# A change to a kernel

A Trainium2 kernel in raw Bass. Each change is traced through the code before it is run; then its result is given, and at the end why.

## The inputs

From the reference program:

~~~python
kernel_name = 'mk_conv_preact_d2_conv_nhwc64_81653b'
_drawn_inputs = setup_inputs
def setup_inputs(seed: int = 0):
    np.random.seed(seed)
    _w = jnp.asarray
    def _rec_inputs():
        import jax
        import jax.numpy as jnp
        _gk = jax.random.key(seed)
        x = -0.000125 + 0.9999 * jax.random.normal(jax.random.fold_in(_gk, 1), (8, 256, 256, 64), jnp.float32)
        return x
    x = _rec_inputs()
    def _L0_conv_setup():
        import jax, jax.numpy as jnp
        import numpy as np
        B, H, W, C = (8, 256, 256, 64)
        M1, M2 = (32, 32)
        SCALE = 1.0 / (C * C)
        def _compl_mul2d(inp, weights):
            return jnp.einsum('bxyi,ioxy->bxyo', inp, weights)
        key = jax.random.key(seed)
        ku, k1, k2, k3, k4 = jax.random.split(key, 5)
        u = jax.random.normal(ku, (B, H, W, C), dtype=jnp.float32)
        wshape = (C, C, M1, M2)
        w_pos_r = SCALE * jax.random.normal(k1, wshape, dtype=jnp.float32)
        w_pos_i = SCALE * jax.random.normal(k2, wshape, dtype=jnp.float32)
        w_neg_r = SCALE * jax.random.normal(k3, wshape, dtype=jnp.float32)
        w_neg_i = SCALE * jax.random.normal(k4, wshape, dtype=jnp.float32)
        return {'u': u, 'w_pos_r': w_pos_r, 'w_pos_i': w_pos_i, 'w_neg_r': w_neg_r, 'w_neg_i': w_neg_i}
    _L0_conv_all = _L0_conv_setup()
    _L0_conv_in = {k: v for k, v in _L0_conv_all.items() if k in ('w_pos_r', 'w_pos_i', 'w_neg_r', 'w_neg_i', )}
    del _L0_conv_all
    def _L1_conv_setup():
        import jax, jax.numpy as jnp
        import numpy as np
        from jax import lax
        N, H, W, C_IN = (16, 112, 112, 64)
        C_OUT, KSIZE, STRIDE, PAD = (64, 3, 1, 1)
        key = jax.random.key(seed)
        kx, kw = jax.random.split(key)
        x = jax.random.normal(kx, (N, H, W, C_IN), dtype=jnp.float32)
        fan_in = KSIZE * KSIZE * C_IN
        fan_out = KSIZE * KSIZE * C_OUT
        std = np.sqrt(2.0 / (fan_in + fan_out)).astype(np.float32)
        kernels = jax.random.normal(kw, (C_OUT, KSIZE, KSIZE, C_IN), dtype=jnp.float32) * std
        return {'x': x, 'kernels': kernels, 'mode': 0}
    _L1_conv_all = _L1_conv_setup()
    _L1_conv_in = {k: v for k, v in _L1_conv_all.items() if k in ('kernels', )}
    del _L1_conv_all
    return {
        "x": x,
        "L0_conv_w_pos_r": _L0_conv_in["w_pos_r"],
        "L0_conv_w_pos_i": _L0_conv_in["w_pos_i"],
        "L0_conv_w_neg_r": _L0_conv_in["w_neg_r"],
        "L0_conv_w_neg_i": _L0_conv_in["w_neg_i"],
        "L1_conv_kernels": _L1_conv_in["kernels"],
    }
def setup_inputs(seed=0):
    import zlib
    import numpy as np
    out = dict(_drawn_inputs(seed))
    spreads = {}
    factors = {'L0_conv_w_pos_r': 64.0,
     'L0_conv_w_pos_i': 64.0,
     'L0_conv_w_neg_r': 64.0,
     'L0_conv_w_neg_i': 64.0}
    for name, (base, spread) in spreads.items():
        noise = np.random.default_rng([zlib.crc32(name.encode()), seed]).standard_normal(out[name].shape)
        drawn = base * np.exp(spread * noise) if base else spread * noise
        out[name] = jnp.asarray(drawn.astype(out[name].dtype))
    for name, factor in factors.items():
        out[name] = (out[name] * factor).astype(out[name].dtype)
    return out
~~~

## The kernel

This version passes the check below. Parts that the changes do not touch are left out, as marked.

~~~python
import numpy as np
import concourse.bass as bass
from concourse import mybir
from contextlib import ExitStack
F32 = mybir.dt.float32
F32R = mybir.dt.float32r
F16 = mybir.dt.float16
ALU = mybir.AluOpType
ACT = mybir.ActivationFunctionType
AX = mybir.AxisListType
P = 128
B, H, W, C = 8, 256, 256, 64
NKX, NKY = 64, 32
NPIX = H * W
GRP = 2
NORM = float(GRP * NPIX)
EPS = 1e-5
RC = 16
CPI = H // RC
NCH = B * CPI
GIVEN = 1
KC = 4
MC = KC * NKY
WSCALE = 8192.0
CW = {}
# ... lines 26 to 30 left out
NCONST = _at
def constants():
    cst = np.zeros((P, NCONST), np.float64)
    def put(name, a):
        cst[:, CW[name][0]:CW[name][1]] = np.asarray(a).reshape(P, -1)
# ... lines 36 to 55 left out
    same = (k % C) // GRP == (m % C) // GRP
# ... lines 57 to 64 left out
    def __init__(self, eng, sem, before, steps):
        self.eng, self.sem, self.before, self.steps, self.n = eng, sem, before, steps, 0
    def __call__(self, ins):
        self.n += 1
        ins.then_inc(self.sem, 1)
        self.eng.wait_ge(self.sem, self.before + self.n)
    def end(self):
        assert self.n == self.steps, self.n
def program(nc, x, w_pos_r, w_pos_i, w_neg_r, w_neg_i, ker, cst_in, out):
    modes_x = nc.dram_tensor("modes_x", [B, P, NKX * NKY], F32, kind="Internal").ap()
    modes_o = nc.dram_tensor("modes_o", [3, B, NKX, NKY * C], F32, kind="Internal").ap()
    with ExitStack() as ctx:
        sb = lambda name, shape, dt=F32: ctx.enter_context(nc.sbuf_tensor(name, shape, dt))
        sem = lambda name: ctx.enter_context(nc.semaphore(name))
        ps = ctx.enter_context(nc.psum_tensor("ps", [P, 8, 512], F32))
# ... lines 80 to 91 left out
        with ExitStack() as ctx_am:
            room = ctx_am.enter_context(nc.sbuf_tensor("room", [P, 2 * C * MC], F32))
            w_first = [ctx_am.enter_context(nc.semaphore(f"w_in{u}")) for u in range(2)]
# ... lines 95 to 97 left out
def setup(nc, cst_in, ker, ps, cst, con, ones, halves, taps, w_sq, fi_hi, fi_lo):
    with ExitStack() as ctx:
        kw = ctx.enter_context(nc.sbuf_tensor("kw", [C, 9, 2, C], F32))
        w_part = ctx.enter_context(nc.sbuf_tensor("w_part", [P, 1], F32))
        w_junk = ctx.enter_context(nc.sbuf_tensor("w_junk", [P, 3 * 4 * C], F32))
        raw = ctx.enter_context(nc.sbuf_tensor("raw_taps", [P, 3, 4 * C], F32))
        sem = lambda name: ctx.enter_context(nc.semaphore(name))
        consts_in, kernels_in, filled, turned, squared, summed, split = map(
            sem, ("consts_in", "kernels_in", "filled", "turned", "w_squared", "w_summed", "fi_split"))
        block = ctx.enter_context(nc.Block())
        @block.sync
        def _(sync):
            sync.dma_start(cst[:, :], cst_in).then_inc(consts_in, 16)
            for r in range(2):
                sync.dma_start(kw[:, :, r, :], ker.rearrange("o y x i -> o (y x) i")).then_inc(kernels_in, 16)
        @block.tensor
        def _(pe):
            pe.wait_ge(consts_in, 16)
            pe.wait_ge(kernels_in, 32)
            ident64 = con("ident")[0:C, 0:C]
            for tap in range(9):
                last = nc.tensor.transpose(ps[:, tap // 8, (tap % 8) * C:(tap % 8 + 1) * C],
                                           kw[:, tap, :, :].rearrange("o r i -> o (r i)"), ident64)
            last.then_inc(turned, 1)
            pe.wait_ge(squared, 1)
            pe.wait_ge(filled, 2)
            nc.tensor.matmul(ps[:, 2, 0:1], halves[:, :], w_part[:, :], start=True, stop=True).then_inc(summed, 1)
        @block.vector
        def _(dve):
# ... lines 127 to 150 left out
            nc.vector.scalar_tensor_tensor(part(2), raw[:, 1, :], 0.5, raw[:, 0, :], ALU.mult, ALU.add)
            nc.vector.scalar_tensor_tensor(part(3), raw[:, 1, :], 0.5, raw[:, 0, :], ALU.mult, ALU.subtract)
            dve.wait_ge(consts_in, 16)
            nc.vector.tensor_copy(fi_hi[:, :], con("fi")).then_inc(split, 1)
            dve.wait_ge(split, 1)
            nc.vector.tensor_tensor(fi_lo[:, :], con("fi"), fi_hi[:, :].bitcast(F32), ALU.subtract)
            dve.wait_ge(summed, 1)
            nc.vector.tensor_copy(w_sq[:, :], ps[:, 2, 0:1])
def weight_chunks(w_pair):
    return [w.rearrange("i o (m k) y -> m i o (k y)", k=KC) for w in w_pair]
def phase_a(nc, x, w_pos, modes_x, ps, con, con_in, ident, ones, mean0, dev0, room, w_first):
    NX = 8
    CB = 4
    CG = 16
    KB = 8
    NTR, NHG, NKB = C // CB, C // CG, NKY // KB
    FIRST = 2
    POOL_ADDS = (4, 6, 9, 11, 14)
    DVE_SUMS = tuple(n for n in range(CPI) if n != FIRST and n not in POOL_ADDS)
    NDS, NPA = len(DVE_SUMS), len(POOL_ADDS)
    HDFT_AT = (1, 3, 6, 9)
    TURN_AT = (10, 11, 12, 13)
    SUMS_AT = 15
    RED_AT = 1
    x_v = x.rearrange("b (n r) (p j) c -> (b n) p r (j c)", r=RC, j=2)
    with ExitStack() as ctx:
        sb = lambda name, shape, dt=F32: ctx.enter_context(nc.sbuf_tensor(name, shape, dt))
        sem = lambda name: ctx.enter_context(nc.semaphore(name))
# ... lines 179 to 200 left out
        STATS = 6
# ... lines 202 to 204 left out
        def _(sync):
            def load(n, u):
                for half in (slice(0, RC // 2), slice(RC // 2, RC)):
                    sync.dma_start(xt[:, u, half, :], x_v[n][:, half]).then_inc(x_in[u], 16)
            for u in range(NX):
                load(u, u)
# ... lines 211 to 222 left out
        def _(pe):
            def over_h(b, q):
                pe.wait_ge(gh_even, b * (NTR // 2) + NTR // 2)
                pe.wait_ge(gh_odd, b * (NTR // 2) + NTR // 2)
                pe.wait_ge(xh_evac, b * NHG + (q + 1))
                pe.wait_ge(xc_ready, b + GIVEN)
                for n, (g, f) in enumerate(((0, 0), (0, 1), (1, 0), (1, 1))):
                    lo = 64 * g + 32 * f
                    last = nc.tensor.matmul(ps[:, 6 + q % 2, :], fh[:, g, f, :],
                                            gh[:, CG * q:CG * (q + 1), lo:lo + NKY], start=(n == 0), stop=(n == 3))
                last.then_inc(hdft_done, 1)
            def turn_modes(b, q):
                pe.wait_ge(xh_evac, b * NHG + (NHG + 2))
                pe.wait_ge(xc_evac, b * NKB + (q + 1))
                for i in range(KB // 2):
                    ky = KB * q + 2 * i
                    last = nc.tensor.transpose(ps[:, 2 + q % 2, i * P:(i + 1) * P],
                                               xh[:, ky:ky + 2, :].rearrange("p y c -> p (y c)"), ident)
                last.then_inc(mode_turned, 1)
            def sums(b):
                pe.wait_ge(xc_evac, b * NKB + (NKB + 2))
                pe.wait_ge(red_ready, b + 1 + GIVEN)
                nc.tensor.matmul(ps[:, 6, 0:1], red4[:, :, :, :].rearrange("p a g e -> p (a g e)"),
                                 ones[:, 0:1], start=True, stop=True)
                nc.tensor.matmul(ps[:, 6, 1:2], con("pair_re"), xc[:, 0, 0:1],
                                 start=True, stop=True).then_inc(sums_done, 1)
            def rest(b, n):
                if n in HDFT_AT:
                    over_h(b, HDFT_AT.index(n))
                if n in TURN_AT:
                    turn_modes(b, TURN_AT.index(n))
                if n == SUMS_AT:
                    sums(b)
            def image(b, first=False):
                for n in range(CPI):
# ... lines 258 to 264 left out
                    last.then_inc(dft_done, 1)
                    if not first:
                        rest(b - 1, n)
                pe.wait_ge(dft_evac, b * CPI + (CPI + 2))
# ... lines 269 to 280 left out
        def _(act):
            def take_modes(b, q):
                if q == 0:
                    act.wait_ge(xc_stored, b * 16 + 16)
                act.wait_ge(mode_turned, b * NKB + (q + 1) + GIVEN)
                bank = ps[:, 2 + q % 2, :].rearrange("p (y f k) -> p f k y", y=KB // 2, f=2)
                for f in range(2):
                    for e in range(2):
                        last = nc.scalar.activation(xc[C * f:C * f + C, :, KB * q + e:KB * (q + 1):2],
                                                    bank[C * e:C * e + C, f, :, :], ACT.Copy)
                last.then_inc(xc_evac, 1)
            def image(b, first=False):
                for n in range(CPI):
# ... lines 294 to 297 left out
                    elif n in POOL_ADDS:
                        act.wait_ge(sq_pool_added, b * NPA + POOL_ADDS.index(n) + GIVEN)
                        to = sq[:, 2, :]
                    else:
                        k = DVE_SUMS.index(n)
                        if not first or k >= 2:
                            act.wait_ge(sq_summed, b * NDS + (k - 1) + GIVEN)
                        to = sq[:, k % 2, :]
                    nc.scalar.activation(to, xt[:, n % NX, :, :].rearrange("p r e -> p (r e)"),
                                         ACT.Square).then_inc(sq_done, 1)
                    if not first and n - 1 in TURN_AT:
                        take_modes(b - 1, TURN_AT.index(n - 1))
                act.wait_ge(hdft_done, b * NHG + GIVEN)
                for q in range(0, NTR, 2):
                    act.wait_ge(turned, b * NTR + (q + 1) + GIVEN)
                    nc.scalar.activation(gh[:, CB * q:CB * (q + 1), :].rearrange("p c k -> p (c k)"),
                                         ps[:, 2 + q % 4, :], ACT.Copy).then_inc(gh_even, 1)
            image(0, first=True)
            with act.Fori(1, B) as b:
# ... lines 317 to 325 left out
        def _(dve):
            def sum_chunk(b, n):
                if n in DVE_SUMS:
                    k = DVE_SUMS.index(n)
                    dve.wait_ge(sq_done, b * CPI + (n + 1))
                    if k == 0:
                        dve.wait_ge(totalled, b + GIVEN)
                    nc.vector.tensor_reduce(red[:, k, :], sq[:, k % 2, :].rearrange("p (m g e) -> p g m e", g=C // GRP, e=GRP),
                                            AX.XY, ALU.add).then_inc(sq_summed, 1)
            def sum_acc(b):
                dve.wait_ge(sq_pool_added, b * NPA + NPA + GIVEN)
                nc.vector.tensor_reduce(red[:, NDS, :], acc[:, :].rearrange("p (m g e) -> p g m e", g=C // GRP, e=GRP),
                                        AX.XY, ALU.add).then_inc(acc_summed, 1)
            def group(b):
                dve.wait_ge(acc_summed, b + 1 + GIVEN)
                dve.wait_ge(sq_summed, b * NDS + NDS + GIVEN)
                dve.wait_ge(sums_done, b + GIVEN)
                nc.vector.tensor_reduce(tot[:, :], red[:, :, :].rearrange("p n g -> p g n"), AX.X, ALU.add).then_inc(totalled, 1)
                dve.wait_ge(totalled, b + 1 + GIVEN)
                for a in range(2):
                    last = nc.vector.tensor_copy(red4[:, a, :, :], tot[:, :].unsqueeze(2).broadcast_to([P, C // GRP, GRP]))
                last.then_inc(red_ready, 1)
            def take_h(b, q):
                if q == 0:
                    dve.wait_ge(mode_turned, b * NKB + GIVEN)
                dve.wait_ge(hdft_done, b * NHG + (q + 1) + GIVEN)
                nc.vector.tensor_copy(xh[:, :, CG * q:CG * (q + 1)],
                                      ps[:, 6 + q % 2, :].rearrange("p (c y) -> p y c", c=CG)).then_inc(xh_evac, 1)
            def stats(b):
                dve.wait_ge(sums_done, b + 1 + GIVEN)
                step = Chain(dve, stats_step, b * STATS, STATS)
                step(nc.vector.tensor_copy(tmp[:, 0:2], ps[:, 6, 0:2]))
                step(nc.vector.tensor_scalar(mean0[:, bass.ds(b, 1)], tmp[:, 1:2], 1.0 / NORM, None, ALU.mult))
                step(nc.vector.tensor_tensor(tmp[:, 2:3], tmp[:, 1:2], mean0[:, bass.ds(b, 1)], ALU.mult))
                step(nc.vector.tensor_tensor(dev0[:, bass.ds(b, 1)], tmp[:, 0:1], tmp[:, 2:3], ALU.subtract))
                step(nc.vector.tensor_scalar(tmp[:, 3:4], mean0[:, bass.ds(b, 1)], float(-NPIX), None, ALU.mult))
                step(nc.vector.tensor_tensor(xc[0:C, 0, 0:1], xc[0:C, 0, 0:1], tmp[0:C, 3:4], ALU.add))
                step.end()
                nc.vector.memset(tmp[:, 2:3], 0.0).then_inc(xc_ready, 1)
            def rest(b, n):
                if n == RED_AT:
                    sum_acc(b)
                    group(b)
                if n - 1 in HDFT_AT:
                    take_h(b, HDFT_AT.index(n - 1))
            def image(b, first=False):
                dve.wait_ge(turned, b * NTR + GIVEN)
                for n in range(CPI):
                    dve.wait_ge(dft_done, b * CPI + (n + 1))
                    nc.vector.tensor_copy(gw[:, :, 8 * n:8 * n + 8],
                                          ps[:, n % 2, :].rearrange("p (r c) -> p c r", c=C)).then_inc(dft_evac, 1)
                    if not first:
                        rest(b - 1, n)
                    if 1 <= n:
# ... lines 380 to 385 left out
                sum_chunk(b, CPI - 1)
                if not first:
                    stats(b - 1)
            for i, (s, given) in enumerate(((dft_evac, 2), (xh_evac, 2), (xc_evac, 2), (sq_summed, GIVEN),
                                            (sq_pool_added, GIVEN), (acc_summed, GIVEN), (totalled, GIVEN),
                                            (hdft_done, GIVEN), (turned, GIVEN), (sums_done, GIVEN), (mode_turned, GIVEN),
# ... lines 392 to 398 left out
            stats(B - 1)
        @block.gpsimd
        def _(pool):
            def adds(b):
                for k, n in enumerate(POOL_ADDS):
                    pool.wait_ge(sq_done, b * CPI + (n + 1))
                    pool.wait_ge(sq_pool_added, b * NPA + k + GIVEN)
                    nc.gpsimd.tensor_tensor(acc[:, :], acc[:, :], sq[:, 2, :], ALU.add).then_inc(sq_pool_added, 1)
            def store(b):
                pool.wait_ge(xc_ready, b + 1 + GIVEN)
                pool.dma_start(modes_x[b], xc[:, :, :].rearrange("p k y -> p (k y)")).then_inc(xc_stored, 16)
            pool.dma_start(seed[:, :], con_in).then_inc(xc_stored, 16)
            adds(0)
            with pool.Fori(1, B) as b:
                adds(b)
                store(b - 1)
            store(B - 1)
            pool.wait_ge(xc_stored, B * 16 + 16)
def phase_m(nc, w_pos, w_neg, modes_x, modes_o, ps, con, con_in, dev0, room, w_first):
    NM = NKX // KC
    NW = 4
    TQ = 4
    KT = NKY // TQ
    with ExitStack() as ctx:
        sb = lambda name, shape, dt=F32: ctx.enter_context(nc.sbuf_tensor(name, shape, dt))
        sem = lambda name: ctx.enter_context(nc.semaphore(name))
        wt_first = room[:, :].rearrange("p (u o m) -> p u o m", u=2, o=C)
        wt_rest = sb("m_w", [P, NW - 2, C, MC])
        wt = lambda u: wt_first[:, u] if u < 2 else wt_rest[:, u - 2]
        xs = sb("m_x", [P, 2, B, MC])
        st = sb("m_s", [P, 2, MC, 4 * B])
# ... lines 430 to 441 left out
        HALF = NM // 2
        @block.sync
        def _(sync):
            def load_w(sign, m_half, u):
                sync.dma_start(wt(u)[0:C, :, :], w_v[sign][0][m_half]).then_inc(w_in[u], 16)
            def load_x(m, u):
                sync.dma_start(xs[:, u, :, :], xs_v[m]).then_inc(xs_in[u], 16)
            def multiplied(n):
                sync.wait_ge(o_done, n * KC + (KC + GIVEN))
            for u in range(NW):
                if u < 2:
                    load_x(u, u)
                else:
                    load_w(0, u, u)
            for u in range(NW):
# ... lines 457 to 511 left out
        def _(act):
# ... lines 513 to 518 left out
            def load_w(sign, m_half, w):
                act.dma_start(wt(w)[C:P, :, :], w_v[sign][1][m_half]).then_inc(w_in[w], 16)
            def chunk(t, w, then=None):
                u = w % 2
                act.wait_ge(o_stored[u], t * 128 + (w // 2 * 64 + 16))
                for k in range(KC):
                    act.wait_ge(o_done, t * (NW * KC) + (KC * w + k + 1 + KC) + GIVEN)
                    nc.scalar.activation(ot[:, u, k, :], ps[:, KC * u + k, :], ACT.Copy).then_inc(o_evac, 1)
                if then is not None:
                    load_w(*then, w)
                act.wait_ge(o_evac, t * (NW * KC) + (KC * w + KC + 8))
                for tq in range(TQ):
                    act.dma_start(o_v[t * NW + w, tq], ot[32 * tq:32 * tq + 3 * B, u, :, :]).then_inc(o_stored[u], 16)
# ... lines 532 to 540 left out
def phase_b(nc, x, out, modes_x, modes_o, ps, con, con_in, ident, ones, halves, taps, w_sq, mean0, dev0, fi_hi, fi_lo):
    RB = 8
    NB = H // RB
    NBLK = B * NB
    OB = 2
    NY = H // 4
    NG = B * NY
    NXC = H // RC
    XU = 3
    RING = 16
    ZW = W + 2
    PH = P
    PARTS = (2, 3, 0, 1)
    NP = len(PARTS)
    NV = NP - 1
    NOT = NKY // 8
    NHB = 8
    NTB = 2 * NHB
    CT = C // (2 * NHB)
    HH = H // 2
    NF = 3
    Y0, S0, CV = 0, 2, 4
    x_v = x.rearrange("b (n r) (p j) c -> b n p j r c", r=RC, j=2)
    out_v = out.rearrange("b (n r) (p j) c -> b n p r (j c)", r=RB, j=2)
    with ExitStack() as ctx:
        sb = lambda name, shape, dt=F32: ctx.enter_context(nc.sbuf_tensor(name, shape, dt))
        sem = lambda name: ctx.enter_context(nc.semaphore(name))
        om = sb("b_om", [P, 2, NKY, C])
        xm = sb("b_xm", [P, NKX, NKY])
        oc = sb("b_oc", [P, NKX, NKY])
        sc = sb("b_sc", [P, 56])
        th = sb("b_th", [P, H, C], F32R)
        yb = sb("b_yb", [P, 2, 2, ZW])
        vb = sb("b_vb", [P, 4, 2, NP, PH])
        xt = sb("b_xt", [P, XU, 2, RC, C])
        zh = sb("b_zh", [P, RING, NP, PH], F16)
        zl = sb("b_zl", [P, RING, NP, PH], F16)
        wh = [sb(f"b_wh{i}", [P, NP, 4, C], F16) for i in range(2)]
        wl = [sb(f"b_wl{i}", [P, NP, 4, C], F16) for i in range(2)]
        wc = sb("b_wc", [P, 2, C])
        m1 = sb("b_m1", [P, RB * C])
        diag = sb("b_diag", [P, C])
        seed = sb("b_seed", [1, OB, 8])
        mrow = [sb(f"b_mrow{i}", [P, C]) for i in range(2)]
        ob = sb("b_ob", [P, OB, RB, 2 * C])
        col = {n: sc[:, i:i + 1] for i, n in enumerate(
            ("a_rest", "a_ky0", "a_mirror", "a_dc", "part", "dc", "mean", "mean_d", "var", "sd", "sigma",
             "w1", "w2", "fro", "froot", "f", "sigma_f",
             "rstd0", "rstd1", "inv_f0", "inv_f1", "neg_inv_f0", "neg_inv_f1"))}
        of = lambda name, bn: col[f"{name}{bn % 2}"]
        om_in, xm_in = sem("om_in"), sem("xm_in")
        x_in = [sem(f"bx_in{u}") for u in range(XU)]
        oc_turned, oc_evac = sem("oc_turned"), sem("oc_evac")
        part_ready, group_done, var_ready, sd_ready = map(sem, ("part_ready", "group_done", "b_var_ready", "sd_ready"))
        sig_done, fro_ready, froot_ready = map(sem, ("sig_done", "fro_ready", "froot_ready"))
        mean_ready, mrow_done, om_fixed, next_ready = map(sem, ("mean_ready", "mrow_done", "om_fixed", "next_ready"))
        f_ready, next_wh_ready = sem("f_ready"), sem("next_wh_ready")
        t_done, t_hi, t_lo = map(sem, ("t_done", "t_hi", "t_lo"))
        y_done, y_evac, v_sum, v_diff = map(sem, ("y_done", "y_evac", "v_sum", "v_diff"))
        m1_evac, m1_ready = sem("m1_evac"), sem("m1_ready")
        z_hi, z_lo, conv_done, out_evac = map(sem, ("z_hi", "z_lo", "conv_done", "out_evac"))
        out_stored = [sem(f"out_stored{u}") for u in range(OB)]
        bstep, cleared = sem("bstep"), sem("cleared")
        block = ctx.enter_context(nc.Block())
        YG = 8
        YE = 2
        SLOT = 4
        CG = NP + 1
        STEPS = 36
        banks_at = lambda k: [g for g in (2 * k + NF, 2 * k + NF + 1) if g < NG]
        TB0 = 6
        t_slot = lambda bn, hf, q: q % TB0 if bn == 0 and hf == 0 else q % 2
        LOAD_XM, LOAD_OM, TURN = (4, 6), (8, 9, 10, 11), (12, 13)
        GROUP, NORMS, ROOTS, HIGH_W = 17, 18, 19, 27
        PIECES_AT = (14, 15, 16, 17, 18, 19, 28, 29)
        T_LATER = 19
        def t_bank_at(k):
            b, kb = divmod(k, NB)
            if kb < NHB:
                return b, 1, kb
            if T_LATER <= kb < T_LATER + NHB and b + 1 < B:
                return b + 1, 0, kb - T_LATER
            return None
        def next_image_at(k, whens):
            b, kb = divmod(k, NB)
            return whens.index(kb) if b + 1 < B and kb in whens else None
        @block.sync
        def _(sync):
            def load_x(m):
                for j in range(2):
                    sync.dma_start(xt[:, m % XU, j, :, :], x_v[m // NXC, m % NXC][:, j]).then_inc(x_in[m % XU], 16)
# ... lines 632 to 645 left out
        def _(pe):
            def turn_modes(bn, q):
                if q == 0:
                    pe.wait_ge(om_in, bn * 64 + 64)
                    pe.wait_ge(t_lo, bn * NTB + GIVEN)
                if q >= 2:
                    pe.wait_ge(oc_evac, bn * NOT + (q - 1))
                for i in range(4):
                    ky = 8 * q + 2 * i
                    last = nc.tensor.transpose(ps[:, S0 + q % 2, i * P:(i + 1) * P],
                                               om[:, 0, ky:ky + 2, :].rearrange("p y c -> p (y c)"), ident)
                last.then_inc(oc_turned, 1)
            def group_sums(bn):
                pe.wait_ge(part_ready, bn + 1 + GIVEN)
                nc.tensor.matmul(ps[:, S0, 0:1], con("pair_all"), col["part"], start=True, stop=True)
                nc.tensor.matmul(ps[:, S0, 1:2], con("pair_re"), col["dc"], start=True, stop=True).then_inc(group_done, 1)
            def norm_sums(bn):
                pe.wait_ge(var_ready, bn + 1)
                nc.tensor.matmul(ps[:, S0, 2:3], halves[:, :], col["var"], start=True, stop=True).then_inc(sig_done, 1)
                pe.wait_ge(mean_ready, bn + 1)
                nc.tensor.matmul(ps[:, S0 + 1, 0:C], ones[:, :], diag[:, :], start=True, stop=True).then_inc(mrow_done, 1)
            def t_bank(bn, hf, q):
                if hf == 0 and q == 0:
                    pe.wait_ge(om_fixed, bn + 1)
                    pe.wait_ge(fro_ready, bn + 1)
                first = bn == 0 and hf == 0
                if first and q >= TB0:
                    pe.wait_ge(t_lo, q - TB0 + 1 + GIVEN)
                if not first and (hf == 1 or q >= 2):
                    pe.wait_ge(t_lo, bn * NTB + (hf * NHB + q - 1) + GIVEN)
                for i in range(CT):
                    for half in range(2):
                        c = CT * q + i + half * (C // 2)
                        last = nc.tensor.matmul(ps[64 * half:64 * half + 64, S0 + t_slot(bn, hf, q), i * HH:(i + 1) * HH],
                                                om[:, :, :, c].rearrange("p f y -> p (f y)"), con("eh")[:, hf * HH:(hf + 1) * HH],
                                                start=True, stop=True)
                last.then_inc(t_done, 1)
            def y_bank(g):
                b, n = divmod(g, NY)
                m = g // 4
                if g % 4 == 0:
                    pe.wait_ge(x_in[m % XU], m // XU * 32 + 32)
                if n % (NY // 2) == 0:
                    pe.wait_ge(t_lo, b * NTB + (NHB + n // (NY // 2) * NHB) + GIVEN)
                pe.wait_ge(y_evac, g + 1)
                pe.wait_ge(v_sum, g - 1 + SLOT)
                bank = Y0 + g % 2
                for k in range(2):
                    r = (g % 4) * 4 + 2 * k
                    for jj in range(2):
                        j = 1 - jj
                        nc.tensor.matmul(ps[:, bank, k * W + jj * P:k * W + (jj + 1) * P],
                                         xt[:, m % XU, j, r:r + 2, :].rearrange("p r c -> p (r c)"), ident, is_transpose=True,
                                         start=(k == 0 and jj == 0), stop=False, skip_group_check=True)
                for k in range(2):
                    r = 4 * n + 2 * k
                    for f in (fi_hi, fi_lo):
                        last = nc.tensor.matmul(ps[:, bank, k * W:(k + 1) * W],
                                                th[:, r:r + 2, :].rearrange("p r c -> p (r c)"), f[:, :],
                                                start=False, stop=(f is fi_lo and k == 1), skip_group_check=True)
                last.then_inc(y_done, 1)
            def product(k, i):
                b, kb = divmod(k, NB)
                first_block, last_block = kb == 0, kb == NB - 1
                if i == 0:
                    pe.wait_ge(z_lo, 2 * k + (2 if last_block else 3) + SLOT)
                    if first_block:
                        pe.wait_ge(next_ready, b + 1)
                    pe.wait_ge(m1_evac, k + GIVEN)
                else:
                    pe.wait_ge(out_evac, k * NV + i)
                pairs = range(4 * kb - (0 if first_block else 1), 4 * kb + (4 if last_block else 5))
                pairs = sorted(pairs, key=lambda q: not 4 * kb <= q < 4 * kb + 4)
                part = PARTS[i]
                n, total = 0, 3 * len(pairs)
# ... lines 721 to 734 left out
            norm_sums(0)
            for q in range(NHB):
                t_bank(0, 0, q)
            for g in range(NF):
                y_bank(g)
            for k in range(NBLK):
# ... lines 741 to 743 left out
                for i in range(NP):
                    product(k, i)
                    if i == 1:
                        turn = next_image_at(k, TURN)
                        if turn is not None:
                            for q in range(NOT // 2):
                                turn_modes(b + 1, NOT // 2 * turn + q)
                        if next_image_at(k, (GROUP,)) is not None:
                            group_sums(b + 1)
                        if next_image_at(k, (NORMS,)) is not None:
                            norm_sums(b + 1)
                        if t_bank_at(k):
                            t_bank(*t_bank_at(k))
        def z_slot(t, g):
            return t[:, (2 * g) % RING:(2 * g) % RING + 2, :, :].rearrange("p k v e -> p (k v e)")
        def v_slot(g):
            return vb[:, g % 4, :, :, :].rearrange("p k v e -> p (k v e)")
        @block.scalar
        def _(act):
            def load_om(bn, piece):
                form, ri = divmod(piece, 2)
                act.wait_ge(t_done, bn * NTB + GIVEN)
                act.dma_start(om[NKX * ri:NKX * ri + NKX, form, :, :].rearrange("p y o -> p (y o)"),
                              modes_o[form + ri, bn]).then_inc(om_in, 16)
            def load_xm(bn, piece):
                act.wait_ge(part_ready, bn + GIVEN)
                rows = slice(NKX // 2 * piece, NKX // 2 * (piece + 1))
                act.dma_start(xm[:, rows, :].rearrange("p k y -> p (k y)"),
                              modes_x[bn].rearrange("p (k y) -> p k y", y=NKY)[:, rows, :].rearrange("p k y -> p (k y)")).then_inc(xm_in, 16)
            def take_modes(bn, q):
                if q == 0:
                    act.wait_ge(part_ready, bn + GIVEN)
                act.wait_ge(oc_turned, bn * NOT + (q + 1))
                bank = ps[:, S0 + q % 2, :].rearrange("p (y f k) -> p f k y", y=4, f=2)
                for f in range(2):
                    last = nc.scalar.activation(oc[C * f:C * f + C, :, 8 * q:8 * q + 8:2], bank[0:C, f, :, :], ACT.Copy)
                for f in range(2):
                    last = nc.scalar.activation(oc[C * f:C * f + C, :, 8 * q + 1:8 * q + 8:2], bank[C:P, f, :, :], ACT.Copy)
                last.then_inc(oc_evac, 1)
            def roots(bn):
                act.wait_ge(var_ready, bn + 1)
                nc.scalar.activation(col["sd"], col["var"], ACT.Sqrt).then_inc(sd_ready, 1)
                act.wait_ge(fro_ready, bn + 1)
                nc.scalar.activation(col["froot"], col["fro"], ACT.Sqrt).then_inc(froot_ready, 1)
            def high_weights(bn):
                act.wait_ge(f_ready, bn + 1)
                nc.scalar.activation(wh[bn % 2][:, :, :, :], taps[:, :, :, :], ACT.Copy, scale=col["f"]).then_inc(next_wh_ready, 1)
            def t_high(bn, hf, q):
                if q == 0 and bn > 0:
                    act.wait_ge(y_done, (bn - 1) * NY + (hf + 1) * (NY // 2) + YG)
                act.wait_ge(t_done, bn * NTB + (hf * NHB + q + 1) + GIVEN)
                for half in range(2):
                    c = CT * q + half * (C // 2)
                    last = nc.scalar.activation(
                        th[64 * half:64 * half + 64, hf * HH:(hf + 1) * HH, c:c + CT],
                        ps[64 * half:64 * half + 64, S0 + t_slot(bn, hf, q), :].rearrange("p (c h) -> p h c", c=CT),
                        ACT.Copy)
                last.then_inc(t_hi, 1)
            def take_y(g):
                act.wait_ge(y_done, g + 1 + YG)
                act.wait_ge(v_diff, g - 1 + SLOT)
                nc.scalar.activation(yb[:, g % 2, :, 1:1 + W], ps[:, Y0 + g % 2, :].rearrange("p (k w) -> p k w", k=2),
                                     ACT.Copy).then_inc(y_evac, 1)
            def high(g, k):
                for s in (v_sum, v_diff):
                    act.wait_ge(s, g + 1 + SLOT)
                if k > 0:
                    act.wait_ge(conv_done, (k - 1) * NP + CG)
                if g % NY == 0:
                    act.wait_ge(f_ready, g // NY + 1)
                nc.scalar.activation(z_slot(zh, g), v_slot(g), ACT.Copy, scale=of("rstd", g // NY)).then_inc(z_hi, 1)
            def take_m1(k):
                act.wait_ge(conv_done, NP * k + 1 + CG)
                act.wait_ge(out_evac, NV * k + 1)
                nc.scalar.activation(m1[:, :], ps[:, CV, :], ACT.Copy, scale=of("inv_f", k // NB)).then_inc(m1_evac, 1)
            for piece in range(4):
                load_om(0, piece)
# ... lines 821 to 825 left out
            high_weights(0)
            for q in range(NHB):
                t_high(0, 0, q)
            act.wait_ge(cleared, 1)
# ... lines 830 to 832 left out
            for k in range(NBLK):
# ... lines 834 to 837 left out
                for g in banks_at(k):
                    high(g, k)
                if t_bank_at(k):
                    t_high(*t_bank_at(k))
                piece = next_image_at(k, LOAD_XM)
                if piece is not None:
                    load_xm(b + 1, piece)
                piece = next_image_at(k, LOAD_OM)
                if piece is not None:
                    load_om(b + 1, piece)
                turn = next_image_at(k, TURN)
                if turn is not None:
                    for q in range(NOT // 2):
                        take_modes(b + 1, NOT // 2 * turn + q)
                if next_image_at(k, (ROOTS,)) is not None:
                    roots(b + 1)
                if next_image_at(k, (HIGH_W,)) is not None:
                    high_weights(b + 1)
        @block.vector
        def _(dve):
            v = nc.vector
            def terms_rest(bn, step):
                dve.wait_ge(oc_evac, bn * NOT + NOT)
                dve.wait_ge(xm_in, bn * 32 + 32)
                step(v.tensor_tensor(col["dc"], oc[:, 0, 0:1], xm[:, 0, 0:1], ALU.add))
                step(v.scalar_tensor_tensor(xm[:, :, 1:], xm[:, :, 1:], 2.0, oc[:, :, 1:], ALU.mult, ALU.add))
            def sum_rest(bn, step):
                step(v.scalar_tensor_tensor(xm[:, :, 1:], xm[:, :, 1:], 1.0, oc[:, :, 1:], ALU.mult, ALU.mult,
                                            accum_out=col["a_rest"]))
            def sum_ky0(bn, step):
                step(v.scalar_tensor_tensor(xm[:, :, 0], xm[:, :, 0], 4.0, oc[:, :, 0], ALU.mult, ALU.add))
                step(v.scalar_tensor_tensor(xm[:, :, 0], xm[:, :, 0], 1.0, oc[:, :, 0], ALU.mult, ALU.mult,
                                            accum_out=col["a_ky0"]))
                step(v.scalar_tensor_tensor(xm[:, 1:32, 1], oc[:, 1:32, 0], 2.0, oc[:, 63:32:-1, 0],
                                            ALU.mult, ALU.mult, accum_out=col["a_mirror"]))
                step(v.tensor_tensor(col["a_dc"], oc[:, 0, 0:1], oc[:, 0, 0:1], ALU.mult))
                step(v.tensor_tensor(col["w1"], col["a_mirror"], col["a_dc"], ALU.add))
                step(v.tensor_tensor(col["w1"], col["w1"], con("sgnh"), ALU.mult))
                step(v.scalar_tensor_tensor(col["w2"], col["a_ky0"], 0.5, col["w1"], ALU.mult, ALU.add))
                step(v.scalar_tensor_tensor(col["part"], col["a_rest"], 2.0, col["w2"], ALU.mult, ALU.add))
                v.memset(sc[:, 47:48], 0.0).then_inc(part_ready, 1)
            def moments(bn, step):
                dve.wait_ge(group_done, bn + 1)
                step(v.tensor_scalar(col["mean_d"], ps[:, S0, 1:2], 1.0 / NORM, None, ALU.mult))
                step(v.tensor_tensor(col["mean"], col["mean_d"], mean0[:, bn:bn + 1], ALU.add))
                step(v.scalar_tensor_tensor(col["w1"], ps[:, S0, 0:1], 1.0 / NPIX, dev0[:, bn:bn + 1], ALU.mult, ALU.add))
                step(v.tensor_tensor(col["w2"], col["mean_d"], col["mean_d"], ALU.mult))
                step(v.scalar_tensor_tensor(col["w1"], col["w1"], 1.0 / NORM, col["w2"], ALU.mult, ALU.subtract))
                step(v.tensor_scalar(col["var"], col["w1"], 0.0, EPS, ALU.max, ALU.add))
                v.tensor_scalar(diag[:, :], con("diag_top"), col["mean"], None, ALU.mult).then_inc(mean_ready, 1)
                v.memset(sc[:, 47:48], 0.0).then_inc(var_ready, 1)
            def fix_modes(bn, step):
                mean_row = mrow[bn % 2]
                dve.wait_ge(mrow_done, bn + 1)
                dve.wait_ge(bstep, step.before + step.n)
                step(v.tensor_copy(mean_row[:, :], ps[:, S0 + 1, 0:C]))
                step(v.scalar_tensor_tensor(om[0:1, 0, 0, :], mean_row[0:1, :], float(-NPIX), om[0:1, 0, 0, :], ALU.mult, ALU.add))
                step(v.scalar_tensor_tensor(om[NKX:NKX + 1, 1, 0, :], mean_row[NKX:NKX + 1, :], float(NPIX),
                                            om[NKX:NKX + 1, 1, 0, :], ALU.mult, ALU.add))
                v.memset(sc[:, 47:48], 0.0).then_inc(om_fixed, 1)
                dve.wait_ge(sig_done, bn + 1)
                step(v.tensor_tensor(col["fro"], ps[:, S0, 2:3], w_sq[:, :], ALU.add))
                v.memset(sc[:, 47:48], 0.0).then_inc(fro_ready, 1)
            def scales(bn, step):
# ... lines 902 to 912 left out
                step(v.scalar_tensor_tensor(col["sigma_f"], col["sigma"], 0.5, col["f"], ALU.mult, ALU.mult))
                v.memset(sc[:, 47:48], 0.0).then_inc(f_ready, 1)
            def weights(bn, step):
                flat = lambda t: t[:, :, :, :].rearrange("p a q o -> p (a q o)")
                dve.wait_ge(next_wh_ready, bn + 1)
                step(v.scalar_tensor_tensor(flat(wl[bn % 2]), flat(taps), col["f"], flat(wh[bn % 2]), ALU.mult, ALU.subtract))
            def centre(bn, step):
                for r in range(2):
                    half = slice(C * r, C * r + C)
                    v.tensor_scalar(wc[half, :, :], taps[half, 2:4, 1 + r, :], col["f"][half], None, ALU.mult)
                step(v.memset(sc[:, 47:48], 0.0))
                wide = con("diag2").unsqueeze(1).broadcast_to([P, 2, C])
                step(v.scalar_tensor_tensor(wc[:, :, :], wide, col["sigma_f"], wc[:, :, :], ALU.mult, ALU.add))
                for r in range(2):
                    half = slice(C * r, C * r + C)
                    v.tensor_copy(wh[bn % 2][half, 2:4, 1 + r, :], wc[half, :, :])
                step(v.memset(sc[:, 47:48], 0.0))
                for r in range(2):
                    half = slice(C * r, C * r + C)
                    v.tensor_tensor(wl[bn % 2][half, 2:4, 1 + r, :], wc[half, :, :], wh[bn % 2][half, 2:4, 1 + r, :], ALU.subtract)
                step(v.memset(sc[:, 47:48], 0.0))
                step.end()
                v.memset(sc[:, 47:48], 0.0).then_inc(next_ready, 1)
            def t_low(bn, hf, q):
                dve.wait_ge(t_hi, bn * NTB + (hf * NHB + q + 1))
                rows = slice(hf * HH, (hf + 1) * HH)
                for half in range(2):
                    c = CT * q + half * (C // 2)
                    mine, other = slice(64 * half, 64 * half + 64), slice(64 * (1 - half), 64 * (1 - half) + 64)
                    last = v.tensor_tensor(th[other, rows, c:c + CT],
                                           ps[mine, S0 + t_slot(bn, hf, q), :].rearrange("p (c h) -> p h c", c=CT),
                                           th[mine, rows, c:c + CT].bitcast(F32), ALU.subtract)
                last.then_inc(t_lo, 1)
            def sums(g):
                dve.wait_ge(y_evac, g + 1 + YE)
                dve.wait_ge(z_lo, g + 1)
                even = yb[:, g % 2, :, 1 + PH:1 + W]
                odd = ps[:, Y0 + g % 2, :].rearrange("p (k w) -> p k w", k=2)[:, :, 0:PH]
                v.tensor_tensor(vb[:, g % 4, :, 2, :], even, odd, ALU.add)
                v.tensor_tensor(vb[:, g % 4, :, 3, :], even, odd, ALU.subtract).then_inc(v_sum, 1)
            def low(g):
                dve.wait_ge(z_hi, g + 1)
                v.scalar_tensor_tensor(z_slot(zl, g), v_slot(g), of("rstd", g // NY), z_slot(zh, g),
                                       ALU.mult, ALU.subtract).then_inc(z_lo, 1)
            def take(k, i):
                inv_f, neg_inv_f = of("inv_f", k // NB), of("neg_inv_f", k // NB)
                dve.wait_ge(conv_done, k * NP + (i + 1) + CG)
                bank = ps[:, CV + i, :].rearrange("p (r o) -> p r o", o=C)
                start = m1[:, :].rearrange("p (r o) -> p r o", o=C)
                even, odd = ob[:, k % OB, :, 0:C], ob[:, k % OB, :, C:2 * C]
                if i == 1:
                    dve.wait_ge(out_stored[k % OB], k // OB * 16 + 16)
                    dve.wait_ge(m1_ready, k + 1)
                    v.scalar_tensor_tensor(even, bank, inv_f, start, ALU.mult, ALU.add)
                    v.scalar_tensor_tensor(odd, bank, neg_inv_f, start, ALU.mult, ALU.add).then_inc(out_evac, 1)
                else:
                    dve.wait_ge(out_evac, k * NV + NV + 1)
                    side, scale = ((even, inv_f), (odd, neg_inv_f))[i - 2]
                    v.scalar_tensor_tensor(side, bank, scale, side, ALU.mult, ALU.add).then_inc(out_evac, 1)
            pieces = (terms_rest, sum_rest, sum_ky0, moments, fix_modes, scales, weights, centre)
            v.memset(sc[:, 46:47], 0.0).then_inc(y_done, YG)
            for i, (s, given) in enumerate(((t_done, GIVEN), (t_lo, GIVEN), (part_ready, GIVEN),
                                            (conv_done, CG), (y_evac, YE), (out_evac, NV), (m1_evac, GIVEN),
                                            (z_lo, SLOT), (v_sum, SLOT), (v_diff, SLOT))):
                v.memset(sc[:, 32 + i:33 + i], 0.0).then_inc(s, given)
            v.memset(yb[:, :, :, 0:1], 0.0)
            v.memset(yb[:, :, :, 1 + W:], 0.0).then_inc(cleared, 1)
            step = Chain(dve, bstep, 0, STEPS)
            for piece in pieces:
                piece(0, step)
            for q in range(NHB):
                t_low(0, 0, q)
            for g in range(NF):
                sums(g)
                low(g)
            for k in range(NBLK):
                b, kb = divmod(k, NB)
                if kb == 0:
                    step = Chain(dve, bstep, (b + 1) * STEPS, STEPS)
                new = banks_at(k)
                if k > 0:
                    take(k - 1, 2)
                for g in new[:1]:
                    sums(g)
                if k > 0:
                    take(k - 1, 3)
                for g in new[1:]:
                    sums(g)
                for g in new:
                    low(g)
                if t_bank_at(k):
                    t_low(*t_bank_at(k))
                take(k, 1)
                piece = next_image_at(k, PIECES_AT)
                if piece is not None:
                    pieces[piece](b + 1, step)
            for i in (2, 3):
                take(NBLK - 1, i)
        @block.gpsimd
        def _(pool):
            def diffs(g):
                pool.wait_ge(y_evac, g + 1 + YE)
                pool.wait_ge(z_lo, g + 1)
                cols = yb[:, g % 2, :, :].rearrange("p k (g e) -> p k g e", g=2)
                nc.gpsimd.tensor_tensor(vb[:, g % 4, :, 0:2, :], cols[:, :, :, 0:PH], cols[:, :, :, 1:1 + PH], ALU.subtract)\
                    .then_inc(v_diff, 1)
            def add_mean(k):
                pool.wait_ge(m1_evac, k + 1 + GIVEN)
                if k % NB == 0:
                    pool.wait_ge(next_ready, k // NB + 1)
                rows = m1[:, :].rearrange("p (r o) -> p r o", o=C)
                nc.gpsimd.tensor_tensor(rows, rows, mrow[k // NB % 2][:, :].unsqueeze(1).broadcast_to([P, RB, C]), ALU.add)\
                    .then_inc(m1_ready, 1)
            for g in range(NF):
                diffs(g)
            for k in range(NBLK):
                for g in banks_at(k):
                    diffs(g)
                add_mean(k)
_INS = ["x", "L0_conv_w_pos_r", "L0_conv_w_pos_i", "L0_conv_w_neg_r", "L0_conv_w_neg_i", "L1_conv_kernels"]
def kernel(**inputs):
    import concourse.bacc as bacc
    from concourse.bass_utils import run_bass_kernel_spmd
    nc = bacc.Bacc("TRN2", target_bir_lowering=False, num_devices=1)
    arrays, args = {}, []
    for name in _INS:
        arrays[name] = np.ascontiguousarray(inputs[name])
    arrays["constants"] = constants()
    for name, a in arrays.items():
        args.append(nc.dram_tensor(name, a.shape, mybir.dt.from_np(a.dtype), kind="ExternalInput").ap())
    out = nc.dram_tensor("out", (B, H, W, C), F32, kind="ExternalOutput").ap()
    program(nc, *args, out)
    r = run_bass_kernel_spmd(nc, [arrays], core_ids=[0])
    return r.results[0]["out"]
~~~

## The check

Each version is built for the chip and then run in the instruction-level simulator with its race detector on. The run must end, and the outputs must be finite and agree with the reference within bounds. A version can fail by a data race, a semaphore race, a deadlock, NaN or inf, wrong values, a read of memory that it has not written, or a refusal by the build. The simulator fills memory that was never written with NaN and refuses most reads of bytes that still belong to an earlier tile. The race detector takes semaphore waits and drains, with what follows from them, as order. Queue order serves between TensorE's matmuls and transposes, except in the row-tile case below; on another engine it does not order a compute instruction's write after an earlier compute instruction's read, whatever the distance. It also counts as data races, when nothing orders them, two engines on one PSUM bank and 32-partition quadrant, reads included; two matmuls from different row tiles of one tiling mode into one bank and quadrant; and two Pool instructions in which different Q7 cores both read or both write the same 16 partitions, the cores being counted from each operand's start partition. A wait on an engine's compute instruction covers its earlier compute instructions. Most reads of SBUF or PSUM bytes last written under another tensor's name are refused, padding included.

## Change 1, to the kernel above

~~~diff
--- before.py
+++ after.py
@@ -570,6 +570,7 @@
         oc = sb("b_oc", [P, NKX, NKY])
         sc = sb("b_sc", [P, 56])
         th = sb("b_th", [P, H, C], F32R)
+        ts = sb("b_ts", [P, CT * HH])
         yb = sb("b_yb", [P, 2, 2, ZW])
         vb = sb("b_vb", [P, 4, 2, NP, PH])
         xt = sb("b_xt", [P, XU, 2, RC, C])
@@ -595,7 +596,7 @@
         sig_done, fro_ready, froot_ready = map(sem, ("sig_done", "fro_ready", "froot_ready"))
         mean_ready, mrow_done, om_fixed, next_ready = map(sem, ("mean_ready", "mrow_done", "om_fixed", "next_ready"))
         f_ready, next_wh_ready = sem("f_ready"), sem("next_wh_ready")
-        t_done, t_hi, t_lo = map(sem, ("t_done", "t_hi", "t_lo"))
+        t_done, t_kept, t_hi, t_lo, t_low_top = map(sem, ("t_done", "t_kept", "t_hi", "t_lo", "t_low_top"))
         y_done, y_evac, v_sum, v_diff = map(sem, ("y_done", "y_evac", "v_sum", "v_diff"))
         m1_evac, m1_ready = sem("m1_evac"), sem("m1_ready")
         z_hi, z_lo, conv_done, out_evac = map(sem, ("z_hi", "z_lo", "conv_done", "out_evac"))
@@ -670,9 +671,9 @@
                     pe.wait_ge(fro_ready, bn + 1)
                 first = bn == 0 and hf == 0
                 if first and q >= TB0:
-                    pe.wait_ge(t_lo, q - TB0 + 1 + GIVEN)
+                    pe.wait_ge(t_hi, q - TB0 + 1)
                 if not first and (hf == 1 or q >= 2):
-                    pe.wait_ge(t_lo, bn * NTB + (hf * NHB + q - 1) + GIVEN)
+                    pe.wait_ge(t_hi, bn * NTB + (hf * NHB + q - 1))
                 for i in range(CT):
                     for half in range(2):
                         c = CT * q + i + half * (C // 2)
@@ -791,7 +792,11 @@
             def t_high(bn, hf, q):
                 if q == 0 and bn > 0:
                     act.wait_ge(y_done, (bn - 1) * NY + (hf + 1) * (NY // 2) + YG)
-                act.wait_ge(t_done, bn * NTB + (hf * NHB + q + 1) + GIVEN)
+                n = bn * NTB + hf * NHB + q
+                act.wait_ge(t_done, n + 1 + GIVEN)
+                if n >= 1:
+                    act.wait_ge(t_lo, n + GIVEN)
+                nc.scalar.activation(ts[:, :], ps[:, S0 + t_slot(bn, hf, q), :], ACT.Copy).then_inc(t_kept, 1)
                 for half in range(2):
                     c = CT * q + half * (C // 2)
                     last = nc.scalar.activation(
@@ -933,16 +938,6 @@
                 step(v.memset(sc[:, 47:48], 0.0))
                 step.end()
                 v.memset(sc[:, 47:48], 0.0).then_inc(next_ready, 1)
-            def t_low(bn, hf, q):
-                dve.wait_ge(t_hi, bn * NTB + (hf * NHB + q + 1))
-                rows = slice(hf * HH, (hf + 1) * HH)
-                for half in range(2):
-                    c = CT * q + half * (C // 2)
-                    mine, other = slice(64 * half, 64 * half + 64), slice(64 * (1 - half), 64 * (1 - half) + 64)
-                    last = v.tensor_tensor(th[other, rows, c:c + CT],
-                                           ps[mine, S0 + t_slot(bn, hf, q), :].rearrange("p (c h) -> p h c", c=CT),
-                                           th[mine, rows, c:c + CT].bitcast(F32), ALU.subtract)
-                last.then_inc(t_lo, 1)
             def sums(g):
                 dve.wait_ge(y_evac, g + 1 + YE)
                 dve.wait_ge(z_lo, g + 1)
@@ -980,8 +975,6 @@
             step = Chain(dve, bstep, 0, STEPS)
             for piece in pieces:
                 piece(0, step)
-            for q in range(NHB):
-                t_low(0, 0, q)
             for g in range(NF):
                 sums(g)
                 low(g)
@@ -1000,8 +993,6 @@
                     sums(g)
                 for g in new:
                     low(g)
-                if t_bank_at(k):
-                    t_low(*t_bank_at(k))
                 take(k, 1)
                 piece = next_image_at(k, PIECES_AT)
                 if piece is not None:
@@ -1016,6 +1007,20 @@
                 cols = yb[:, g % 2, :, :].rearrange("p k (g e) -> p k g e", g=2)
                 nc.gpsimd.tensor_tensor(vb[:, g % 4, :, 0:2, :], cols[:, :, :, 0:PH], cols[:, :, :, 1:1 + PH], ALU.subtract)\
                     .then_inc(v_diff, 1)
+            def t_low(bn, hf, q, k=None):
+                n = bn * NTB + hf * NHB + q
+                pool.wait_ge(t_kept, n + 1)
+                pool.wait_ge(t_hi, n + 1)
+                if k is not None:
+                    pool.wait_ge(m1_ready, k + 1)
+                rows = slice(hf * HH, (hf + 1) * HH)
+                for half, landed in enumerate((t_low_top, t_lo)):
+                    c = CT * q + half * (C // 2)
+                    mine, other = slice(64 * half, 64 * half + 64), slice(64 * (1 - half), 64 * (1 - half) + 64)
+                    nc.gpsimd.tensor_tensor(th[other, rows, c:c + CT],
+                                                   ts[mine, :].rearrange("p (c h) -> p h c", c=CT),
+                                                   th[mine, rows, c:c + CT].bitcast(F32), ALU.subtract).then_inc(landed, 1)
+                    pool.wait_ge(landed, n + 1 + (GIVEN if half else 0))
             def add_mean(k):
                 pool.wait_ge(m1_evac, k + 1 + GIVEN)
                 if k % NB == 0:
@@ -1023,12 +1028,16 @@
                 rows = m1[:, :].rearrange("p (r o) -> p r o", o=C)
                 nc.gpsimd.tensor_tensor(rows, rows, mrow[k // NB % 2][:, :].unsqueeze(1).broadcast_to([P, RB, C]), ALU.add)\
                     .then_inc(m1_ready, 1)
+            for q in range(NHB):
+                t_low(0, 0, q)
             for g in range(NF):
                 diffs(g)
             for k in range(NBLK):
                 for g in banks_at(k):
                     diffs(g)
                 add_mean(k)
+                if t_bank_at(k):
+                    t_low(*t_bank_at(k), k)
 _INS = ["x", "L0_conv_w_pos_r", "L0_conv_w_pos_i", "L0_conv_w_neg_r", "L0_conv_w_neg_i", "L1_conv_kernels"]
 def kernel(**inputs):
     import concourse.bacc as bacc
~~~

### Trace

1. The diff, hunk by hunk.
 - New SBUF tensor `ts`, [P, CT * HH].
 - New semaphores `t_kept` and `t_low_top`.
 - PE `t_bank`: its two waits before overwriting a t slot move from `t_lo` to `t_hi`.
 - ACT `t_high`: a new wait on `t_lo`, then a Copy of the whole bank to `ts` with `t_kept` += 1, before the two `th` writes.
 - DVE: `t_low` and its two call sites go.
 - Pool: new `t_low` reads `ts` and `th` and writes `th`, with one semaphore per half. It is called eight times before the first `diffs`, then after `add_mean(k)`.

2. Shapes and space. CT = 64/16 = 4 and HH = 128, so `ts` is 512 fp32, 2048 bytes. The printed phase_b tensors before it come to 196160 bytes: om 16384, xm and oc 16384, sc 224, th 65536, yb 4128, vb 16384, xt 24576, zh and zl 32768, wh and wl 8192, wc 512, m1 2048, diag 256, seed 64, mrow 512, ob 8192. With `ts` that is 198208. The Trainium skill's SBUF page gives about 208 KiB usable, leaving about 14,600 for the outer tensors. Their declarations and `NCONST` are left out, so the total cannot be formed.

3. Operand legality. ACT reads `ps[:, S0 + slot, :]`, one 2 KiB bank, and writes fp32 `ts` in SBUF. Pool takes `ts[mine, :]`, `th[mine...]` and `th[other...]`, all SBUF, so the PSUM bar on GpSimd is respected. Each view is 64 partitions starting at 0 or 64, free shape [128, 4]. The `"p (c h) -> p h c"` view of `ts` matches the one formerly taken of PSUM, and the copy is fp32 to fp32, so each difference is the same number. The output is still the F32R tensor `th`. All 512 columns on both partition halves are filled by the 4 x 2 matmuls before `t_done`. Values are unchanged.

4. Does PE overwrite a slot before ACT has read it? ACT is now the only reader, and `last.then_inc(t_hi, 1)` follows both the `ts` copy and the `th` copies. `t_hi` has no given amount.
 - First half, q=6, slot 0: last user n=0, wait `t_hi` >= 1. q=7: slot 1, n=1, wait >= 2.
 - Second half, q=0, slot 0: last user n=6, wait 0+(8+0-1) = 7. q=1: slot 1, last user n=7, wait 8.
 - Middle, bn=1 hf=0 q=2, n=18: slot 0, last user n=16, wait 17.
 - bn=7 hf=1 q=7, n=127: wait 126, last user n=125.
 The counts are exact. For bn>=1, hf=0, q<2 there is no such wait, but `turn_modes` already waited `t_lo` >= bn*16+1, and `om_fixed` and `fro_ready` cover DVE's later reads of S0 and S0+1.

5. The removed DVE block carried `dve.wait_ge(t_hi, ...)`. What leaned on it? Slots 2 to 5 are banks 4 to 7, later written by `product`. `y_bank(0)` makes PE wait `t_lo` >= 0+8+1 = 9, which needs eight Pool `t_low` calls, each after its `t_hi`. PE is therefore past all ACT reads of those banks before `product(0, 0)`. DVE's writes of `mrow` and the scale columns are ordered by `m1_ready`, `conv_done` and `z_hi`, none of which came through `t_low`. The waits inside `scales` are left out and untouched.

6. Is `ts` safe against overwriting? ACT, for n>=1, waits `t_lo` >= n+1. That is the given 1 plus n Pool increments, so `t_low` n-1 has finished its second half; its first half is earlier and was waited on. For n=0 nothing has read `ts`. Pool reads only after `t_kept` >= n+1 and `t_hi` >= n+1, so the bytes are written under that name first. This closes both ways.

7. `th` itself. ACT writes partitions 0-63 at columns 4q and 64-127 at 32+4q; Pool writes 64-127 at 4q and 0-63 at 32+4q. They are disjoint. `y_bank` reads after `t_lo` of the whole half: 9, 17, 25 and so on. For half 0 alone, `t_low_top` is waited on before half 1 issues, so `t_lo` covers it. Reuse at n=16: ACT waits `y_done` >= 32+8 at q=0, and Pool follows via `t_hi`, hence after PE's reads of the first half. For bn=1, hf=1 the wait is 64+8. Pool's earlier reads are behind ACT's `t_lo` wait.

8. Pool cores, counted from each operand's start. In half 0 core 0 reads partitions 0-15 and writes 64-79; in half 1 core 0 reads 64-79 and writes 0-15. In `diffs` and `add_mean` core 4 handles 64-79. An unordered neighbour would therefore be a race. Before a loop call, `pool.wait_ge(m1_ready, k + 1)` waits for `add_mean(k)`, covering the `diffs` before it. Between halves stands `t_low_top` >= n+1. After half 1 stands `t_lo` >= n+2, before the next `diffs` or `t_low`. The first eight calls are the first Pool instructions of the block. Every pair is ordered.

9. Semaphore ambiguity. `t_lo` now has DVE's given 1 and Pool's increments. `turn_modes(0, 0)` waits for 1: could Pool's first increment meet it instead? Pool's first needs `t_hi`, from `t_done`, from PE's `t_bank(0, 0, 0)`, behind `norm_sums(0)` and `om_fixed` >= 1. `om_fixed` needs `terms_rest`, hence `oc_evac` >= 4 and PE's turns, after that wait; it is also after DVE's given. Later, ACT's wait n+1 and Pool's wait n+2 each need every increment possible by then. At `y_bank(32)`, k=14, the target 17 equals the maximum, since the next t banks start at kb=19. `t_kept` and `t_low_top` each step once per n, in order 0 to 127.

10. Deadlock. Start: ACT t_high 0, Pool t_low 0, ACT t_high 1, and so on to 7; PE q=6 needs only `t_hi` 1. `diffs(0)` comes after, and nothing in those eight steps needs `v_diff`. Middle, k=3, n=11: Pool runs `diffs(9)`, `diffs(10)`, `add_mean(3)`, then `t_low`. ACT's `t_high` needs `t_lo` 12, which is Pool's call at k=2, needing `m1_ready` 3 and ACT's t_high of k=2. PE's t bank 11 needs `t_hi` 10 and comes after `product(3, 1)`, which needs `take(2, 1)`, hence `m1_ready` 3. ACT's `high(9)` and `high(10)` need `v_diff`, issued on Pool ahead of `t_low`. ACT's `take_m1` line is left out, but there is no printed call after the loop or later in its body, so it lies in the loop's hidden head, ahead of `t_high`. If it is `take_m1(k)`, as the last `add_mean` demands, `add_mean(k)` does not wait for `t_high(k)`. At k=19, n=16 needs `t_lo` 17, from k=7. The last pair is n=127 at k=231; later k add no call. No cycle appears.

11. Weighing. The riskiest new access is Pool's partition-crossing write of `th` between full-height Pool instructions; `pool.wait_ge(m1_ready, k + 1)` and the two `landed` waits close it. `ts` reuse is closed by ACT's `t_lo` wait. What stays open is the unseen part of the SBUF total. The forecast is that the version passes.

Verdict before the run: it passes the check (chance of passing: 81 in 100).

### Result

The version passed the check. It also gave the right result on a Trainium2 chip.

## Why change 1 passed

A near version failed with a data race:

~~~text
RaceCondition: Serialization hazard (Pool instruction with Q7 core 4 writing SBUF partitions 64-79 then Pool instruction with Q7 core 0 writing SBUF partitions 64-79): the earlier instruction is Pool instruction #76 and engine Pool is only synchronized with Pool instructions through #75 when the current instruction issues; two Q7 cores both reading, or both writing, the same 16 SBUF partitions at the same time can corrupt data and hang the Pool engine (seen on trn2 hardware). Make the Pool engine wait for the earlier instruction's completion before it issues the current one.
Earlier instruction:
[cut]
~~~

From that version to this one (the hunks that bear on the fault; one other is left out):

~~~diff
--- before.py
+++ after.py
@@ -1008,16 +1008,18 @@
                 nc.gpsimd.tensor_tensor(vb[:, g % 4, :, 0:2, :], cols[:, :, :, 0:PH], cols[:, :, :, 1:1 + PH], ALU.subtract)\
                     .then_inc(v_diff, 1)
-            def t_low(bn, hf, q):
+            def t_low(bn, hf, q, k=None):
                 n = bn * NTB + hf * NHB + q
                 pool.wait_ge(t_kept, n + 1)
                 pool.wait_ge(t_hi, n + 1)
+                if k is not None:
+                    pool.wait_ge(m1_ready, k + 1)
                 rows = slice(hf * HH, (hf + 1) * HH)
-                for half in range(2):
+                for half, landed in enumerate((t_low_top, t_lo)):
                     c = CT * q + half * (C // 2)
                     mine, other = slice(64 * half, 64 * half + 64), slice(64 * (1 - half), 64 * (1 - half) + 64)
-                    last = nc.gpsimd.tensor_tensor(th[other, rows, c:c + CT],
+                    nc.gpsimd.tensor_tensor(th[other, rows, c:c + CT],
                                                    ts[mine, :].rearrange("p (c h) -> p h c", c=CT),
-                                                   th[mine, rows, c:c + CT].bitcast(F32), ALU.subtract)
-                last.then_inc(t_lo, 1)
+                                                   th[mine, rows, c:c + CT].bitcast(F32), ALU.subtract).then_inc(landed, 1)
+                    pool.wait_ge(landed, n + 1 + (GIVEN if half else 0))
             def add_mean(k):
                 pool.wait_ge(m1_evac, k + 1 + GIVEN)
@@ -1036,5 +1038,5 @@
                 add_mean(k)
                 if t_bank_at(k):
-                    t_low(*t_bank_at(k))
+                    t_low(*t_bank_at(k), k)
 _INS = ["x", "L0_conv_w_pos_r", "L0_conv_w_pos_i", "L0_conv_w_neg_r", "L0_conv_w_neg_i", "L1_conv_kernels"]
 def kernel(**inputs):
~~~

It could most easily have broken where full-height Pool instructions meet the new `t_low`. Its first half writes `th[other, ...]` from partition 64, so core 0, counted from the operand's start, writes 64-79. `add_mean(k)` starts at partition 0, so core 4 writes 64-79. Issue order on Pool does not keep these apart; the Trainium skill's GPSIMD page says consecutive Pool instructions are no barrier between cores, and the message states the same-16-partitions hazard.

The line that orders them is `pool.wait_ge(m1_ready, k + 1)`. It waits for `add_mean(k)` and so also covers the `diffs` before it.

The near version lacked that line. Its message has core 4 writing 64-79, then core 0 writing 64-79, with Pool synchronized only through #75 while the earlier instruction is #76. That fits `add_mean` followed by the first half of `t_low`, likely at k = 0, since the printed text is cut before the pair is named.

In the other direction, `pool.wait_ge(landed, ...)` on `t_lo` holds back the next `diffs`. Its core 4 would read and write partitions that core 0 of `t_low` reads in half 1 and writes in half 0. A version without only that wait was not run.

The trace in hindsight. The forecast was right, and step 8 decided it: it counted cores from each operand's start and named the `m1_ready` wait. Steps 4, 6, 9 and 10 recount correctly, as does the byte sum of step 2. For the race between different cores, the `t_low_top` wait closes nothing that the `m1_ready` and `t_lo` waits leave open: both halves give 64-79 to core 0. The result settles the doubt left in step 2, whether the SBUF total fits, and the placement of `take_m1` that step 10 inferred from left-out lines, so far as it bears on deadlock. Step 5 also leaned on unseen waits in `scales`.

To carry over. When work moved to Pool reads or writes partitions from a start other than 0 beside full-height Pool instructions, count the Q7 cores from each operand's start and find a completion wait before it and after it.
